# Spreading the dense residual pass over hops 1 and 2, and giving edgeless nodes many zero rows instead of one

A Trainium2 kernel in raw Bass, reviewed for correctness before it was run.

## The reference

~~~python
import numpy as np
import jax
import jax.numpy as jnp
def _softmax(x, axis=-1):
    return jax.nn.softmax(x, axis=axis)
def _gelu(x):
    return jax.nn.gelu(x, approximate=True)
def _silu(x):
    return jax.nn.silu(x)
def _sigmoid(x):
    return jax.nn.sigmoid(x)
def _layernorm(x, axis=-1, eps=1e-05):
    m = jnp.mean(x, axis=axis, keepdims=True)
    v = jnp.var(x, axis=axis, keepdims=True)
    return (x - m) / jnp.sqrt(v + eps)
def _scatter_add(tgt, idx, src, axis=0):
    return tgt.at[idx].add(src)
def _segment_sum(src, seg, n):
    return jax.ops.segment_sum(src, seg, n)
kernel_name = 'mk_gnn_preln_d1_gnn_r32_e59da9'
def setup_inputs(seed: int=0):
    np.random.seed(seed)
    _w = jnp.asarray
    def _rec_inputs():
        import jax
        import jax.numpy as jnp
        _gk = jax.random.key(seed)
        x = -0.0003713 + 1 * jax.random.normal(jax.random.fold_in(_gk, 1), (50000, 128), jnp.float32)
        src = jax.random.randint(jax.random.fold_in(_gk, 2), (25000,), 0, 50000, jnp.int32)
        dst = jax.random.randint(jax.random.fold_in(_gk, 3), (25000,), 0, 50000, jnp.int32)
        _o = jnp.argsort(dst, stable=True)
        src = src[_o]
        dst = dst[_o]
        edge_type_64 = jax.random.randint(jax.random.fold_in(_gk, 12), (25000,), 0, 64, jnp.int32)
        return (x, src, dst, edge_type_64)
    x, src, dst, edge_type_64 = _rec_inputs()
    def _L0_gnn_setup():
        import jax, jax.numpy as jnp
        import numpy as np
        N_HOPS = 3
        N_ENTITIES = 3125
        EMB = 128
        N_EDGES = 18750
        N_REL = 64
        key = jax.random.key(seed)
        k1, k2, k3, k4, k5, k6 = jax.random.split(key, 6)
        entity_emb = jax.random.normal(k1, (N_ENTITIES, EMB), dtype=jnp.float32)
        edge_emb = jax.random.normal(k2, (N_REL, EMB), dtype=jnp.float32)
        q_w = jax.random.normal(k3, (EMB, EMB), dtype=jnp.float32) * (1.0 / np.sqrt(EMB))
        k_w = jax.random.normal(k4, (EMB, EMB), dtype=jnp.float32) * (1.0 / np.sqrt(EMB))
        edge_index = jax.random.randint(k5, (2, N_EDGES), 0, N_ENTITIES, dtype=jnp.int64)
        edge_type = jax.random.randint(k6, (N_EDGES,), 0, N_REL, dtype=jnp.int64)
        return {'entity_emb': entity_emb, 'edge_emb': edge_emb, 'q_w': q_w, 'k_w': k_w, 'edge_index': edge_index, 'edge_type': edge_type, 'mess_dropout': 0}
    _L0_gnn_all = _L0_gnn_setup()
    _L0_gnn_in = {k: v for k, v in _L0_gnn_all.items() if k in ('edge_emb', 'q_w', 'k_w')}
    del _L0_gnn_all
    return {'x': x, 'src': src, 'dst': dst, 'edge_type_64': edge_type_64, 'L0_gnn_edge_emb': _L0_gnn_in['edge_emb'], 'L0_gnn_q_w': _L0_gnn_in['q_w'], 'L0_gnn_k_w': _L0_gnn_in['k_w']}
def reference(x, src, dst, edge_type_64, L0_gnn_edge_emb, L0_gnn_q_w, L0_gnn_k_w):
    import jax
    import jax.numpy as jnp
    def _L0_gnn_ref(entity_emb, edge_emb, q_w, k_w, edge_index, edge_type, mess_dropout):
        import jax, jax.numpy as jnp
        import numpy as np
        N_HOPS = 3
        N_ENTITIES = 3125
        EMB = 128
        N_EDGES = 18750
        N_REL = 64
        head = edge_index[0]
        tail = edge_index[1]
        rel = edge_emb[edge_type]
        n = entity_emb.shape[0]
        agg = entity_emb
        out = jnp.zeros_like(entity_emb)
        for _ in range(N_HOPS):
            h = agg[head]
            t = agg[tail]
            left = h @ q_w
            right = jnp.tanh(rel * t @ k_w)
            att = jnp.sum(left * right, axis=1)
            seg_max = jax.ops.segment_max(att, head, num_segments=n)
            e = jnp.exp(att - seg_max[head])
            seg_sum = jax.ops.segment_sum(e, head, num_segments=n)
            w = e / seg_sum[head]
            msg = w[:, None] * rel * t
            summed = jax.ops.segment_sum(msg, head, num_segments=n)
            cnt = jax.ops.segment_sum(jnp.ones_like(att), head, num_segments=n)
            agg = summed / jnp.maximum(cnt, 1.0)[:, None]
            norm = jnp.linalg.norm(agg, axis=1, keepdims=True)
            agg = agg / jnp.maximum(norm, 1e-12)
            out = out + agg + entity_emb
        return out
    edge_index = jnp.stack([src, dst])
    h = jnp.maximum(_layernorm(x, axis=-1), 0.0)
    x = x + _L0_gnn_ref(h, L0_gnn_edge_emb, L0_gnn_q_w, L0_gnn_k_w, edge_index, edge_type_64, 0)
    return x
_drawn_inputs = setup_inputs
def setup_inputs(seed=0):
    import zlib
    import numpy as np
    out = dict(_drawn_inputs(seed))
    spreads = {}
    factors = {}
    for name, (base, spread) in spreads.items():
        noise = np.random.default_rng([zlib.crc32(name.encode()), seed]).standard_normal(out[name].shape)
        drawn = base * np.exp(spread * noise) if base else spread * noise
        out[name] = jnp.asarray(drawn.astype(out[name].dtype))
    for name, factor in factors.items():
        out[name] = (out[name] * factor).astype(out[name].dtype)
    return out
~~~

## The kernel before

This version passed the check below.

Parts that the change does not touch are left out, as marked.

~~~python
from contextlib import ExitStack
import concourse.bass as bass
from concourse import mybir
F32 = mybir.dt.float32
I32 = mybir.dt.int32
U8 = mybir.dt.uint8
BF16 = mybir.dt.bfloat16
ALU = mybir.AluOpType
ACT = mybir.ActivationFunctionType
N, E, D, NREL = 50000, 25000, 128, 64
HOPS = 3
R = 125
DP = 129
NT = E // R
P = 128
NS = NT * P
GT = 4
NG = NT // GT
HT = NT // 2
HG = NG // 2
K = 4
GC = [0, 13, 26, 39, NG]
TC = [GT * g for g in GC]
Q = TC[1]
NTP = K * Q
CG = [GC[c + 1] - GC[c] for c in range(K)]
CT = [TC[c + 1] - TC[c] for c in range(K)]
TS = 5
RS = 4
NB = 5
LAG = NB + 1
DE = 16
NDE = 13
XE = 3
EROWS = P * DE
SC = 256
LOGN = 15
DC = 16
DX = 3
DROWS = P * DC
ZP, ZC, ZR = 80, 5375, 1075
NZ = N * DP // (ZP * ZC)
ND = -(-(N - NDE * EROWS) // DROWS)
BIG = 2.0e38
LOWEST = -1.0e38
EPS = 1e-5
PADKEY = 65536.0
NOSEG = 200.0
NTYPES_PAD = 64.0
LN_SUM, LN_DIF, LN_Q, LN_A, LN_Y, LN_RS, LN_NB = range(7)
LN_D2, LN_V, LN_VE = LN_A, LN_DIF, LN_Q
RSQRT_BITS = 1597463007.0
NPH = LOGN - 8
UNITS = [list(range(g, min(g + 2, GC[c + 1]))) for c in range(K) for g in range(GC[c], GC[c + 1], 2)]
NU = len(UNITS)
STEPS = [NU + 2, NG + 3, NG + 3]
LAST = K - 1
STAGES = 8
PLACES = [3, 2, 2]
READY_AT = [[[g in u for u in UNITS].index(True) + 2 for g in (GC[c + 1] - 1 for c in range(LAST))],
            [GC[c + 1] + 2 for c in range(LAST)], [GC[c + 1] + 2 for c in range(LAST)]]
PARTS = [26, 13, 13]
EVERY = [1, 1, 2]
COUNTS_AT = [2 + c for c in range(K)]
def place(h, i):
    return divmod(PLACES[h] - 1 + i, PLACES[h])
STAGE_AT = [{(READY_AT[h][c] + place(h, i)[0], place(h, i)[1]): (c, i) for c in range(LAST) for i in range(STAGES)}
            for h in range(HOPS)]
PARTS_AT = [[READY_AT[h][c] + place(h, STAGES - 1)[0] for c in range(LAST)] for h in range(HOPS)]
CARRY_AT = [[PARTS_AT[h][c] - (-CT[c] // PARTS[h]) for c in range(LAST)] for h in range(HOPS)]
# ... lines 71 to 86 left out
SUMS = [sums_by_step(h) for h in range(HOPS)]
def sums_at(h, s):
    return SUMS[h][s] if 0 <= s < STEPS[h] else range(0)
FILL, HOLD = 5, 2
def sums_left(h):
    return range(SUMS[h][-1].stop, GC[LAST])
def sums_mixed(h):
    return sums_left(h)[FILL:len(sums_left(h)) - HOLD]
def sums_held(h):
    return sums_left(h)[-HOLD:]
def sum_behind(h, i):
    return sums_left(h)[i:i + 1] if i < FILL else range(0)
def parts_left(h, j):
    mixed = sums_mixed(h)
    each = -(-CT[LAST] // len(mixed))
    n = j - mixed.start
    return range(min(n * each, CT[LAST]), min((n + 1) * each, CT[LAST]))
def gnn_kernel(nc, x, src, dst, etype, edge_emb, q_w, k_w, out):
    ctx = ExitStack()
    with ctx:
        def sb(name, shape, dt=F32):
            return ctx.enter_context(nc.sbuf_tensor(name, shape, dt))
        def sem(name):
            return ctx.enter_context(nc.semaphore(name))
        def dram(name, shape, dt=F32):
            return nc.dram_tensor(name, shape, dt, kind="Internal").ap()
        hs_d = dram("hs_d", [32768 + 128])
        vs_d = dram("vs_d", [32768])
        lid_d = dram("lid_d", [NTP * R], U8)
        typ_d = dram("typ_d", [NS], U8)
        ntab_d = dram("ntab_d", [N, DP])
        rel_d = dram("rel_d", [NG, P, GT * D])
        acc_d = dram("acc_d", [NG, P, GT * DP])
        agg_d = [dram(f"agg{k}_d", [GT + NS, DP]) for k in range(HOPS - 1)]
        rt = sb("rt", [P, NT, DP])
        segbc = sb("segbc", [P, NT, R], U8)
        tr = sb("tr", [P, TS * GT, DP])
        xr = sb("xr", [P, TS * GT, DP])
        relr = sb("relr", [P, RS * GT, D])
        hr = sb("hr", [P, RS * GT, D])
        turns = sb("turns", [P, 4 * GT, D])
        rtT, thT = turns[:, 0:2 * GT, :], turns[:, 2 * GT:4 * GT, :]
        wr = sb("wr", [P, 2 * GT, D])
        ohT = sb("ohT", [P, 2, GT * P])
        typ = sb("typ", [P, 2, GT * P], U8)
        junk = sb("junk", [P, GT, D], BF16)
# ... lines 133 to 141 left out
        lns = [sb(f"lns{u}", [P, 7, 4 * GT + DE]) for u in range(2)]
        dstats = stats[:, 0:DC, :]
        dlns = [ln[:, :, 0:DC] for ln in lns]
        minus1 = sb("minus1", [1, 1])
        onesr = sb("onesr", [1, P])
# ... lines 147 to 154 left out
        G_, WGF, WGB, GN, GNEG, WGFN, WGBN, GNNEG = range(8)
# ... lines 156 to 180 left out
        C_M, C_Z, C_D, C_F, C_ZS, C_G = range(6)
# ... lines 182 to 209 left out
        LS, LL, LF, LB, LSP = range(5)
# ... lines 211 to 213 left out
        whrow = erow[:, 4, :]
        lid8 = flat[0:Q, 44 * SC:45 * SC].bitcast(U8)[:, 0:K * R].rearrange("p (b r) -> p b r", b=K)
        ty8 = flat[0:HT, 47 * SC:47 * SC + 64].bitcast(U8).rearrange("p (b r) -> p b r", b=2)
        upper = flat[:, HT * DP:NT * DP]
        xe = [upper[:, w * DE * D:(w + 1) * DE * D].rearrange("p (n f) -> p n f", f=D) for w in range(XE)]
        he = upper[:, XE * DE * D:(XE + 1) * DE * D].rearrange("p (n f) -> p n f", f=D)
        zeros = upper[0:ZP, 0:ZR]
        xd = [hr[:, :, :], relr[:, :, :], turns[:, :, :]]
        hd = xr[:, 0:DC, 0:D]
        spare = ohT[:, :, :].rearrange("p u (t f) -> p (u t) f", f=D)
        base_in = [hr[:, w * GT:(w + 1) * GT, :] for w in range(2)]
        one_in = [hr[:, (2 + w) * GT:(3 + w) * GT, :] for w in range(2)]
        two_in = [spare[:, w * GT:(w + 1) * GT, :] for w in range(2)]
        ps = [ctx.enter_context(nc.psum_tensor(f"ps{i}", [P, GT, D], F32)) for i in range(8)]
        def bank(k):
            return ps[k][:, :, :].rearrange("p n f -> p (n f)")
        B_TR, B_KW, B_Z, B_REL, B_T, B_S = 0, 1, 2, 4, 5, 7
        S_LIN, S_ROW, S_CAR, S_W, S_FIX, S_COL = 0, 128, 328, 332, 200, 456
# ... lines 232 to 238 left out
        s_zero = sem("s_zero")
        s_zm = sem("s_zm")
        s_z = sem("s_z")
        s_qT = sem("s_qT")
        s_qTs = sem("s_qTs")
# ... lines 244 to 292 left out
        s_sc = [sem(f"s_sc{r}") for r in range(RS)]
        s_xd = [sem(f"s_xd{u}") for u in range(DX)]
        s_od = [sem(f"s_od{u}") for u in range(DX)]
        s_dln = sem("s_dln")
        s_dh = sem("s_dh")
        s_do = sem("s_do")
        s_num = sem("s_num")
        s_xe = [sem(f"s_xe{u}") for u in range(XE)]
        s_oe = [sem(f"s_oe{u}") for u in range(XE)]
# ... lines 302 to 304 left out
        SORT = [(k, m) for k in range(1, LOGN + 1) for m in range(k - 1, -1, -1)]
# ... lines 306 to 310 left out
            return buf[:, (g % n) * GT:(g % n + 1) * GT, 0:D]
        def ring_rows(buf, g, n):
            return flat2(buf[:, (g % n) * GT:(g % n + 1) * GT, :])
        def edge_rows(g):
            return rt[:, g * GT:(g + 1) * GT, 0:D]
        def slot_rows(table, g):
            return table[GT + g * GT * P:GT + (g + 1) * GT * P, :].rearrange("(p i) f -> p (i f)", p=P)
        def flat2(ap):
            return ap.rearrange("p n f -> p (n f)")
        def uses(g, n):
            return g // n + 1
        def slot_total(r, n):
            return len(range(r, NG, n))
        def t_value(h, g):
            r = g % TS
            if h == 0:
                return 2 * GT * 16 * uses(g, TS)
            return (2 + h - 1) * GT * 16 * slot_total(r, TS) + GT * 16 * uses(g, TS)
        def dense_rows(a, c):
            r0 = min(NDE * EROWS + c * DROWS, N - DROWS)
            return a[r0:r0 + DROWS, :].rearrange("(p j) f -> p j f", p=P)
        def early_rows(a, c):
            return a[c * EROWS:(c + 1) * EROWS, :].rearrange("(p j) f -> p j f", p=P)
        @block.sync
        def _(sp):
            sp.wait_ge(s_zero, 1)
            for t, a in zip(raws, (src, dst, etype)):
                sp.dma_start(t[0:HT, 0:2 * R], a[0:E].rearrange("(p c) -> p c", c=2 * R)).then_inc(s_ld, 16)
            sp.dma_start(qw[:, :], q_w[:, :]).then_inc(s_cl, 16)
            sp.dma_start(kw[:, :], k_w[:, :]).then_inc(s_cl, 16)
            sp.dma_start(emb[:, :], edge_emb[:, :]).then_inc(s_cl, 16)
            sp.wait_ge(s_zm, 1)
            sp.dma_start(agg_d[1][0:GT, :], zeros[0:GT, 0:DP]).then_inc(s_z, 16)
            zt = ntab_d.rearrange("n f -> (n f)").rearrange("(z p k c) -> z p k c", p=ZP, c=ZR, k=ZC // ZR)
            for z in range(NZ):
                sp.dma_start(zt[z], zeros.unsqueeze(1).to_broadcast([ZP, ZC // ZR, ZR])).then_inc(s_z, 16)
            sp.wait_ge(s_go, 1)
            sp.dma_start(hs_d[0:1].rearrange("(a b) -> a b", a=1), minus1[:, :]).then_inc(s_wr, 16)
            sp.dma_start(hs_d[1:32769].rearrange("(p c) -> p c", c=SC), kbuf[0]).then_inc(s_wr, 16)
            sp.dma_start(vs_d.rearrange("(p c) -> p c", c=SC), vbuf).then_inc(s_wr, 16)
            sp.wait_ge(s_wr, 48)
            sp.dma_start(heads, hs_d[1:E + 1].rearrange("(b q r) -> q b r", b=2, r=R)).then_inc(s_rd, 16)
# ... lines 353 to 368 left out
            def load_early(c):
                if c < NDE:
                    if c >= XE:
                        sp.wait_ge(s_oe[c % XE], 16 * (c // XE))
                    sp.dma_start(xe[c % XE], early_rows(x, c)).then_inc(s_xe[c % XE], 16)
            def store_early(c):
                sp.wait_ge(s_de, c + 1)
                sp.dma_start(early_rows(out, c), xe[c % XE]).then_inc(s_oe[c % XE], 16)
            sp.wait_ge(s_z, 16 * (NZ + 1))
            load_early(0)
            sp.dma_start(segbc[:, :, :].rearrange("p n f -> p (n f)"),
                         lid_d[0:E].rearrange("(a b) -> a b", a=1).broadcast_to([P, E])).then_inc(s_bc, 16)
            def load_x(c):
                if c < ND:
                    if c >= DX:
                        sp.wait_ge(s_od[c % DX], 16 * (c // DX))
                    sp.dma_start(xd[c % DX], dense_rows(x, c)).then_inc(s_xd[c % DX], 16)
            def store_out(c):
                sp.wait_ge(s_do, c + 1)
                if c == ND - 1:
                    sp.wait_ge(s_od[(c - 1) % DX], 16 * ((c - 1) // DX + 1))
                sp.dma_start(dense_rows(out, c), xd[c % DX]).then_inc(s_od[c % DX], 16)
            def carries(h, b):
                sp.wait_ge(s_fix, K * h + b + 1)
                for k in range(2):
                    sp.dma_start(rt[R + k:R + k + 1, TC[b]:TC[b + 1], 0:D], fxr[0:CT[b], k, :]).then_inc(s_cy[b], 16)
            def load_last(g):
                if g >= 2:
                    sp.wait_ge(s_ag, (HOPS - 1) * NG + g - 1)
                def rows_of(a):
                    return a.rearrange("p (i f) -> p i f", f=DP)[:, :, 0:D]
                sp.dma_start(base_in[g % 2], rows_of(acc_d[g])).then_inc(s_fl[g % 2], 16)
                sp.dma_start(one_in[g % 2], rows_of(slot_rows(agg_d[0], g))).then_inc(s_fl[g % 2], 16)
                sp.dma_start(two_in[g % 2], rows_of(slot_rows(agg_d[1], g))).then_inc(s_fl[g % 2], 16)
            def store_agg(h, g):
                sp.wait_ge(s_ag, h * NG + g + 1)
                if h == 0 and g % HG == 0:
                    sp.wait_ge(s_num, g // HG + 1)
                sp.dma_start(slot_rows(agg_d[h], g), flat2(rt[:, tiles(g), :])).then_inc(s_cs, 16)
            def sums(h, j):
                if h == HOPS - 1:
                    if j >= LAG - 2:
                        load_last(j - LAG + 2)
                else:
                    if j >= LAG:
                        store_agg(h, j - LAG)
            for h in range(HOPS):
                if h > 0:
                    sp.wait_ge(s_cs, 16 * NG * h)
                    for u in range(DX):
                        sp.wait_ge(s_od[u], 16 * len(range(u, ND, DX)))
                    def load_rel(g):
                        if g < NG:
                            if g >= RS:
                                sp.wait_ge(s_rt, h * NG + g - RS + 1)
                            sp.dma_start(flat2(ring(relr, g, RS)), rel_d[g]).then_inc(s_rl[g % RS], 16)
                    def load_agg(g):
                        if g < NG:
                            if g >= TS:
                                sp.wait_ge(s_att, h * NG + g - TS + 1)
                            sp.dma_start(ring_rows(xr, g, TS), slot_rows(agg_d[h - 1], g)).then_inc(s_lc[g % TS], 16)
                    for g in range(2):
                        load_rel(g)
                        load_agg(g)
                    load_rel(2)
                    load_rel(3)
                for s in range(STEPS[h]):
                    if h == 0:
                        load_early(s + 1)
                        if s + 1 < NU:
                            for g in UNITS[s + 1]:
                                load_types(g)
                        if 0 < s <= NU:
                            for g in UNITS[s - 1]:
                                sp.wait_ge(s_ac, g + 1)
                                sp.dma_start(acc_d[g], ring_rows(xr, g, TS)).then_inc(s_as[g % TS], 16)
                        if 0 < s <= NDE:
                            store_early(s - 1)
                        if s < NU:
                            for g in UNITS[s]:
                                sp.wait_ge(s_rele, g + 1)
                                sp.dma_start(rel_d[g], flat2(ring(relr, g, RS))).then_inc(s_rs[g % RS], 16)
                    else:
                        load_agg(s + 2)
                        load_rel(s + 4)
                    for c in range(LAST):
                        if s == CARRY_AT[h][c]:
                            carries(h, c)
                    for j in sums_at(h, s - 1):
                        sums(h, j)
                if h == 0:
                    for r in range(RS):
# ... lines 461 to 463 left out
                    sp.wait_ge(s_att, NG)
                    for c in range(DX):
                        load_x(c)
                for j in sums_left(h)[:-HOLD]:
                    sums(h, j)
                carries(h, LAST)
                for j in (*sums_held(h), *range(GC[LAST], NG)):
                    sums(h, j)
                if h < HOPS - 1:
                    for g in range(NG - LAG, NG):
                        store_agg(h, g)
                    if h == 0:
                        for c in range(ND):
                            store_out(c)
                            load_x(c + DX)
                else:
                    for g in range(NG - LAG + 2, NG):
                        load_last(g)
            for r in range(RS):
                sp.wait_ge(s_sc[r], 2 * 16 * GT * slot_total(r, RS))
            for u in range(XE):
                sp.wait_ge(s_oe[u], 16 * len(range(u, NDE, XE)))
        @block.gpsimd
        def _(pool):
            G = nc.gpsimd
            def pool_wait(sem_, value):
                pool.wait_ge(sem_, value)
                pool.sem_inc(s_pace, 1)
            G.memset(ident[:, :], 1.0).then_inc(s_const, 1)
            G.iota(pcol[:, :], pattern=[[0, 1]], base=0, channel_multiplier=1,
                   allow_small_or_imprecise_dtypes=True).then_inc(s_const, 1)
            pool.wait_ge(s_const, 2)
            G.affine_select(ident[:, :], ident[:, :], pattern=[[1, P]], base=0, channel_multiplier=-1,
                            compare_op=ALU.is_equal, fill=0.0).then_inc(s_const, 1)
            for k in range(1, 8):
                G.iota(sgn[k], pattern=[[0, SC >> (k + 1)], [-2, 2], [0, 1 << k]], base=1, channel_multiplier=0,
                       allow_small_or_imprecise_dtypes=True).then_inc(s_const, 1)
            G.iota(pbits[:, 8:9], pattern=[[0, 1]], base=0, channel_multiplier=1).then_inc(s_const, 1)
            G.memset(zeros, 0.0).then_inc(s_zm, 1)
            def fetch(row, n, table, idx, done):
                G.indirect_dma_start(out=row, out_offset=None, in_=table[:, :],
                                     in_offset=bass.IndirectOffsetOnAxis(ap=idx[:, n:n + 1], axis=0)).then_inc(done, 16)
            def number(b):
                G.iota(rt[:, b * HT:(b + 1) * HT, D:D + 1].rearrange("p (g i) f -> p g (i f)", i=GT), pattern=[[GT * P, HG], [1, GT]],
                       base=GT + b * HG * GT * P, channel_multiplier=GT, allow_small_or_imprecise_dtypes=True).then_inc(s_num, 1)
            def scatter(h, g, table, width):
                pool_wait(s_ag, h * NG + g + 1)
                for t in range(GT):
                    n = g * GT + t
                    G.indirect_dma_start(out=table[:, :], out_offset=bass.IndirectOffsetOnAxis(ap=lidx[:, n:n + 1], axis=0),
                                         in_=rt[:, n, 0:width], in_offset=None, bounds_check=N - 1,
                                         oob_is_err=False).then_inc(s_sc[g % RS], 16)
            pool_wait(s_idx, 1)
            for g in range(NG):
                if g >= TS:
                    pool_wait(s_rt, g - TS + 1)
                    pool_wait(s_as[g % TS], 16 * (g // TS))
                for t in range(GT):
                    k = (g % TS) * GT + t
                    fetch(tr[:, k, 0:D], g * GT + t, x, tidx, s_t[g % TS])
                    fetch(xr[:, k, 0:D], g * GT + t, x, hidx, s_t[g % TS])
                if g == HG + TS:
                    number(0)
            pool_wait(s_z, 16 * (NZ + 1))
            pool_wait(s_num, 1)
            for g in range(NG):
                if g == 8:
                    pool_wait(s_rt, NG)
                    number(1)
                if g == HG:
                    pool_wait(s_num, 2)
                scatter(0, g, ntab_d, DP)
            for r in range(RS):
                pool_wait(s_sc[r], 16 * GT * slot_total(r, RS))
            for g in range(NG):
                if g >= TS:
                    pool_wait(s_rt, NG + g - TS + 1)
                for t in range(GT):
                    fetch(tr[:, (g % TS) * GT + t, :], g * GT + t, ntab_d, tidx, s_t[g % TS])
            pool_wait(s_cs, 2 * 16 * NG)
            for g in range(NG):
                if g >= TS:
                    pool_wait(s_rt, 2 * NG + g - TS + 1)
                for t in range(GT):
                    fetch(tr[:, (g % TS) * GT + t, :], g * GT + t, agg_d[1], tidx, s_t[g % TS])
            for u in range(DX):
                pool_wait(s_od[u], 16 * len(range(u, ND, DX)))
            for u in range(XE):
                pool_wait(s_oe[u], 16 * len(range(u, NDE, XE)))
            for g in range(NG):
                scatter(2, g, out, D)
        @block.vector
        def _(dve):
            V = nc.vector
# ... lines 558 to 575 left out
            ch.join()
            def layer_norm(st, ln, n, s_out, between=()):
                between = list(between)
                def step(ins):
# ... lines 580 to 595 left out
                for k in range(3):
                    to = LN_RS if y == LN_Y else LN_Y
                    step(V.scalar_tensor_tensor(L(LN_A), L(y), -0.5, L(y), ALU.mult, ALU.mult))
                    step(V.tensor_tensor(L(LN_A), L(LN_A), L(LN_VE), ALU.mult))
                    step(V.scalar_tensor_tensor(L(to), L(LN_A), 1.5, L(y), ALU.add, ALU.mult))
                    y = to
                V.scalar_tensor_tensor(L(LN_NB), L(LN_SUM), -0.5, L(LN_RS), ALU.mult, ALU.mult).then_inc(s_out, 1)
                for work in between:
                    work()
            def dense_out(c, t):
                dve.wait_ge(s_dh, DC * c + t + 1)
                ins = V.scalar_tensor_tensor(xd[c % DX][:, t, :], hd[:, t, :], 3.0, xd[c % DX][:, t, :], ALU.mult, ALU.add)
                if t == DC - 1:
                    ins.then_inc(s_do, 1)
            def dense(c):
                dve.wait_ge(s_xd[c % DX], 16 * (c // DX + 1))
                for t in range(DC):
                    ch.note(V.bn_stats(dstats[:, t, :], xd[c % DX][:, t, :]))
                    if c > 0:
                        dense_out(c - 1, t)
                ch.join()
                layer_norm(dstats, dlns[c % 2], DC, s_dln)
            dve.wait_ge(s_const, 11)
            for k in range(8):
                ch.note(V.tensor_scalar(pbits[:, k:k + 1], pbits[:, 8:9], k, 1, ALU.logical_shift_right, ALU.bitwise_and))
            ch.note(V.tensor_copy(sgn7, sgn[7]))
            ch.join()
            ch.note(V.tensor_scalar(sgnp[:, 0:8], pbits[:, 0:8], -2.0, 1.0, ALU.mult, ALU.add))
# ... lines 624 to 676 left out
            assert at == 0
            dve.wait_ge(s_vx, len(SORT))
            dve.sem_inc(s_go, 1)
            segs = [0]
# ... lines 681 to 806 left out
            def softmax(h, b, stage):
# ... lines 808 to 854 left out
                elif stage == 7:
                    answered()
                    columns(wcol, b)
                    ch.note(V.tensor_tensor(wfl[:, 0:n, 0], wcol[:, part], mfl[:, 0, part], ALU.mult))
                    V.tensor_tensor(wfl[:, 0:n, 1], wcol[:, part], mfl[:, 1, part], ALU.mult).then_inc(s_wf, 1)
            def carries(h, b):
                n, here = CT[b], slice(TC[b], TC[b + 1])
# ... lines 862 to 893 left out
            def norms(h, i):
# ... lines 895 to 903 left out
                ch(V.scalar_tensor_tensor(nsc[0:R, :], y, 1e12, invc[0:R, i * NB * GT:(i + 1) * NB * GT], ALU.min, ALU.mult))
            def scale(h, j):
                u = j % NB
                if h < HOPS - 1:
# ... lines 908 to 934 left out
            def types_hot(g):
                dve.wait_ge(s_ty[g % 2], 16 * (g // 2 + 1))
                if g >= 2:
                    dve.wait_ge(s_rel, g - 1)
                V.tensor_scalar(ohT[0:NREL, g % 2, :], typ[0:NREL, g % 2, :], pcol[0:NREL, :], None, ALU.is_equal).then_inc(s_oh, 1)
            def product(h, g, between=()):
                between = list(between)
                if h == 0:
                    if g == HG:
                        for u in range(XE):
                            dve.wait_ge(s_oe[u], 16 * len(range(u, NDE, XE)))
                    dve.wait_ge(s_rele, g + 1)
                else:
# ... lines 948 to 967 left out
            def scores(h, g):
                left, n = (hr, RS) if h == 0 else (xr, TS)
                wide = h > 0 and g < GC[LAST]
                chunk = [g < end for end in GC[1:]].index(True)
                def score(t):
                    if t == 0:
                        dve.wait_ge(s_zz, h * NG + g + 1)
# ... lines 975 to 990 left out
            for h in range(HOPS):
                for s in range(STEPS[h]):
                    if h == 0:
# ... lines 994 to 1004 left out
                        for t in range(DE):
                            if s < NDE:
                                ch.note(V.bn_stats(stats[:, 4 * GT + t, :], xe[s % XE][:, t, :]))
                            if 0 < s <= NDE:
                                early_out(s - 1, t)
                        softmax(0, *stage_at(0, s, 1))
                        for i, g in enumerate(unit):
                            dve.wait_ge(s_t[g % TS], t_value(0, g))
                            for t in range(GT):
                                j = (g % TS) * GT + t
                                ch.note(V.bn_stats(stats[:, i * GT + t, :], tr[:, j, 0:D]))
                                ch.note(V.bn_stats(stats[:, (2 + i) * GT + t, :], xr[:, j, 0:D]))
                        ch.join()
                        between = []
                        for g in older:
                            between += scores(0, g)
                        if unit:
                            layer_norm(stats, lns[s % 2], 4 * GT + (DE if s < NDE else 0), s_ln, between)
                        else:
                            for work in between:
                                work()
                        softmax(0, *stage_at(0, s, 2))
                    else:
                        weigh = [work for j in sums_at(h, s) for work in weights(h, j)]
                        score = scores(h, s - 3) if s >= 3 else []
                        if s < NG and weigh:
                            product(h, s, weigh)
                        elif s < NG:
                            product(h, s, score)
                            score = []
                        else:
                            for work in weigh:
                                work()
                        softmax(h, *stage_at(h, s, 0))
                        for work in score:
                            work()
                        softmax(h, *stage_at(h, s, 1))
                    for c in range(LAST):
                        if s == CARRY_AT[h][c]:
                            carries(h, c)
                    for j in sums_at(h, s):
                        if h == 0:
                            sums(h, j)
                        else:
                            scaled(h, j)
                    if h == 0 and s in COUNTS_AT:
                        inverse_counts(COUNTS_AT.index(s))
                for i in range(STAGES):
                    softmax(h, LAST, i)
# ... lines 1054 to 1058 left out
                for j in (*sums_held(h), *range(GC[LAST], NG)):
                    sums(h, j)
                scale(h, NG - LAG)
                norms(h, NG // NB - 1)
                for j in range(NG - NB, NG):
                    scale(h, j)
                if h == 0:
                    for c in range(ND):
                        dense(c)
                    for t in range(DC):
                        dense_out(ND - 1, t)
                if h < HOPS - 1:
                    dve.wait_ge(s_ag, h * NG + GC[LAST] + 1)
                    to_pe()
                    ch(V.tensor_copy(ucol[:, LAST - 1:LAST], col(LAST)))
                    for b in range(LAST - 2, -1, -1):
                        ch(V.tensor_tensor(ucol[:, b:b + 1], ucol[:, b + 1:b + 2], col(1 + b), ALU.subtract))
# ... lines 1076 to 1080 left out
        def _(act):
            A = nc.scalar
            act.wait_ge(s_qT, 1)
            A.copy(qwT[:, 0:D], ps[7][:, 0, :]).then_inc(s_qTs, 1)
            act.wait_ge(s_vb, 1)
            turns = 0
            for step, (k, m) in enumerate(SORT):
                v = vT if m > 7 else vbuf
                if k > 8 and m in (k - 1, 7):
                    turns += 1
                    act.wait_ge(s_xv, turns)
                    A.copy(v, bank(1)[:, 0:SC]).then_inc(s_vl, 1)
                    act.wait_ge(s_vl, turns)
                elif step > 0:
                    act.wait_ge(s_vx, step)
                A.copy(vold, v).then_inc(s_vc, 1)
            def relu_rows(ln, n0, src_, dst_, n, done):
                for t in range(n):
                    A.activation(dst_[:, t, :], src_[:, t, :], ACT.Relu, bias=ln[:, LN_NB, n0 + t:n0 + t + 1],
                                 scale=ln[:, LN_RS, n0 + t:n0 + t + 1]).then_inc(done, 1)
            def turned(h, g):
                act.wait_ge(s_rtT, h * NG + g + 1)
                if h * NG + g >= 2:
                    act.wait_ge(s_rg, h * NG + g - 1)
                A.copy(rtT[:, (g % 2) * GT:(g % 2 + 1) * GT, :], ps[B_TR][:, :, :]).then_inc(s_rtTs, 1)
            def tanh(h, g):
                act.wait_ge(s_rg, h * NG + g + 1)
                if h * NG + g >= 2:
                    act.wait_ge(s_zz, h * NG + g - 1)
                A.activation(thT[:, (g % 2) * GT:(g % 2 + 1) * GT, :], ps[B_KW][:, :, :], ACT.Tanh).then_inc(s_th, 1)
            def related(g):
                act.wait_ge(s_rel, g + 1)
                if g >= RS:
                    act.wait_ge(s_rs[g % RS], 16 * (g // RS))
                    act.wait_ge(s_rt, g - RS + 1)
                A.copy(ring(relr, g, RS), ps[B_REL][:, :, :]).then_inc(s_rele, 1)
            def dense(c):
                act.wait_ge(s_dln, c + 1)
                if c > 0:
                    act.wait_ge(s_do, c)
                relu_rows(dlns[c % 2], 0, xd[c % DX], hd, DC, s_dh)
            def exps(h, b):
                act.wait_ge(s_exp, K * h + b + 1)
                if b > 0:
                    A.activation(cell[:, C_F:C_F + 1], cell[:, C_D:C_D + 1], ACT.Exp)
                A.activation(seg_x[0:CT[b], :], seg_x[0:CT[b], :], ACT.Exp).then_inc(s_expd, 1)
            def sums(h, j):
                n0 = h * NG + j
                act.wait_ge(s_T, n0 + 1)
                if j >= 2 * NB and j % NB == 0:
                    act.wait_ge(s_ag, n0 - 2 * NB + 1)
                if n0 > 0:
                    act.wait_ge(s_sq, GT * n0)
                for t in range(GT):
                    n = j * GT + t
                    k = (j % NB) * GT + t
                    A.activation(sqj[0:R, t, :], ps[B_T + j % 2][0:R, t, :], ACT.Square, scale=invc[0:R, n:n + 1],
                                 accum_out=ssq[0:R, j // NB % 2, k:k + 1]).then_inc(s_sq, 1)
                A.copy(edge_rows(j)[0:R], ps[B_T + j % 2][0:R, :, :]).then_inc(s_nr, 1)
            for h in range(HOPS):
                for s in range(STEPS[h]):
                    if h == 0:
# ... lines 1143 to 1146 left out
                        for i in range(2):
                            if i < len(old):
                                tanh(0, old[i])
                            if i < len(unit):
                                related(unit[i])
                        if unit:
                            act.wait_ge(s_ln, s + 1)
                            if s >= 2:
                                act.wait_ge(s_att, UNITS[s - 2][-1] + 1)
                            for i, g in enumerate(unit):
                                relu_rows(lns[s % 2], i * GT, ring(tr, g, TS), ring(tr, g, TS), GT, s_lh)
                                relu_rows(lns[s % 2], (2 + i) * GT, ring(xr, g, TS), ring(hr, g, RS), GT, s_lh)
                        if stage_at(0, s, 2)[1] == 3:
                            exps(0, stage_at(0, s, 2)[0])
                        if s < NDE:
                            if s > 0:
                                act.wait_ge(s_de, s)
                            relu_rows(lns[s % 2], 4 * GT, xe[s % XE], he, DE, s_he)
                    else:
                        if s < NG:
                            turned(h, s)
                        if stage_at(h, s, 0)[1] == 3:
                            exps(h, stage_at(h, s, 0)[0])
                        if 1 <= s <= NG:
                            tanh(h, s - 1)
                    for j in sums_at(h, s - 1):
                        sums(h, j)
                for j in sums_left(h)[:2]:
                    sums(h, j)
                exps(h, LAST)
                for j in (*sums_left(h)[2:], *range(GC[LAST], NG)):
                    sums(h, j)
                if h == 0:
                    for c in range(ND):
                        dense(c)
        @block.tensor
        def _(pe):
            T = nc.tensor
            pe.wait_ge(s_const, 3)
            pe.wait_ge(s_cl, 48)
            T.transpose(ps[7][:, 0, :], qw[:, :], ident[:, :]).then_inc(s_qT, 1)
# ... lines 1188 to 1222 left out
            T.matmul(bank(5)[:, 0:2 * NT], onesr[:, :], erow[:, WGF:WGB + 1, :].rearrange("p k n -> p (k n)"), start=True, stop=True)
            T.matmul(bank(6)[:, 0:NT], onesr[:, :], erow[:, G_, :], start=True, stop=True).then_inc(s_segp, 1)
            def ends(b):
                n = CT[b]
# ... lines 1227 to 1245 left out
            def keys(h, g):
                pe.wait_ge(s_rtTs, h * NG + g + 1)
                if h * NG + g > 0:
                    pe.wait_ge(s_th, h * NG + g)
                T.matmul(bank(B_KW), kw[:, :], flat2(rtT[:, (g % 2) * GT:(g % 2 + 1) * GT, :]), start=True, stop=True).then_inc(s_rg, 1)
            def back(h, g):
                wide = h > 0 and g < GC[LAST]
# ... lines 1253 to 1299 left out
            def sums(h, j):
                if j in GC:
                    pe.wait_ge(s_cy[GC.index(j)], 32 * (h + 1))
                pe.wait_ge(s_w, h * NG + j + 1)
                if h * NG + j >= 2:
# ... lines 1305 to 1308 left out
            for h in range(HOPS):
# ... lines 1310 to 1352 left out
                if h < HOPS - 1:
# ... lines 1354 to 1357 left out
                    asked()
                    T.matmul(bank(B_S)[:, S_COL + K:S_COL + K + LAST], qw[:, :], ucol[:, :], start=True, stop=True).then_inc(s_segp, 1)
_INS = ['x', 'src', 'dst', 'edge_type_64', 'L0_gnn_edge_emb', 'L0_gnn_q_w', 'L0_gnn_k_w']
def kernel(**inputs):
# ... lines 1362 to 1367 left out
    for name in _INS:
        a = _np.ascontiguousarray(inputs[name])
        arrays[f"in_{name}_dram"] = a
        args.append(nc.dram_tensor(f"in_{name}_dram", a.shape, _mybir.dt.from_np(a.dtype), kind="ExternalInput").ap())
    args.append(nc.dram_tensor("out_0_dram", (50000, 128), _mybir.dt.float32, kind="ExternalOutput").ap())
# ... lines 1373 to 1376 left out
~~~

## The change

The dense pass writes x + 3·relu(layernorm(x)) for every node. It used to run as 13 early chunks plus a long burst after hop 0. Here 5 chunks stay early, 12 stay in the burst, and 8 move into idle steps of hops 1 and 2, using `hr` for the rows and `ohT` and `wr` for the normalised values. The zero template for `ntab_d` now carries an index in its last column, so nodes without a segment point at 2500 different zero rows of `agg_d[1]` rather than all at row 0. Slot numbers and `slot_rows` move up to start at `ZROWS` to match.

~~~diff
--- before.py
+++ after.py
@@ -29,19 +29,22 @@
 RS = 4
 NB = 5
 LAG = NB + 1
 DE = 16
-NDE = 13
+NDE = 5
 XE = 3
 EROWS = P * DE
 SC = 256
 LOGN = 15
 DC = 16
 DX = 3
 DROWS = P * DC
-ZP, ZC, ZR = 80, 5375, 1075
-NZ = N * DP // (ZP * ZC)
+ZP, ZT, NZ = 100, 25, 10
+ZK = N // (NZ * ZP * ZT)
+ZROWS = ZP * ZT
 ND = -(-(N - NDE * EROWS) // DROWS)
+LATE_AT = [1, 7, 13, 19]
+NDB = ND - (HOPS - 1) * len(LATE_AT)
 BIG = 2.0e38
 LOWEST = -1.0e38
 EPS = 1e-5
 PADKEY = 65536.0
@@ -100,8 +103,12 @@
     mixed = sums_mixed(h)
     each = -(-CT[LAST] // len(mixed))
     n = j - mixed.start
     return range(min(n * each, CT[LAST]), min((n + 1) * each, CT[LAST]))
+def late_at(h, s):
+    return range(0) if s not in LATE_AT else range(NDB + (h - 1) * len(LATE_AT) + LATE_AT.index(s), ND)[:1]
+def room_of(c):
+    return (c % DX, c // DX + 1) if c < NDB else (0, len(range(0, NDB, DX)) + c - NDB + 1)
 def gnn_kernel(nc, x, src, dst, etype, edge_emb, q_w, k_w, out):
     ctx = ExitStack()
     with ctx:
         def sb(name, shape, dt=F32):
@@ -116,9 +123,9 @@
         typ_d = dram("typ_d", [NS], U8)
         ntab_d = dram("ntab_d", [N, DP])
         rel_d = dram("rel_d", [NG, P, GT * D])
         acc_d = dram("acc_d", [NG, P, GT * DP])
-        agg_d = [dram(f"agg{k}_d", [GT + NS, DP]) for k in range(HOPS - 1)]
+        agg_d = [dram(f"agg{k}_d", [ZROWS + NS, DP]) for k in range(HOPS - 1)]
         rt = sb("rt", [P, NT, DP])
         segbc = sb("segbc", [P, NT, R], U8)
         tr = sb("tr", [P, TS * GT, DP])
         xr = sb("xr", [P, TS * GT, DP])
@@ -216,11 +223,16 @@
         ty8 = flat[0:HT, 47 * SC:47 * SC + 64].bitcast(U8).rearrange("p (b r) -> p b r", b=2)
         upper = flat[:, HT * DP:NT * DP]
         xe = [upper[:, w * DE * D:(w + 1) * DE * D].rearrange("p (n f) -> p n f", f=D) for w in range(XE)]
         he = upper[:, XE * DE * D:(XE + 1) * DE * D].rearrange("p (n f) -> p n f", f=D)
-        zeros = upper[0:ZP, 0:ZR]
+        zeros = upper[0:ZP, 0:ZT * DP]
         xd = [hr[:, :, :], relr[:, :, :], turns[:, :, :]]
         hd = xr[:, 0:DC, 0:D]
+        late = [ohT[:, :, :].rearrange("p u (t f) -> p (u t) f", f=D), wr[:, :, :]]
+        def dense_x(c):
+            return xd[room_of(c)[0]]
+        def dense_h(c, t):
+            return hd[:, t, :] if c < NDB else late[t // (DC // 2)][:, t % (DC // 2), :]
         spare = ohT[:, :, :].rearrange("p u (t f) -> p (u t) f", f=D)
         base_in = [hr[:, w * GT:(w + 1) * GT, :] for w in range(2)]
         one_in = [hr[:, (2 + w) * GT:(3 + w) * GT, :] for w in range(2)]
         two_in = [spare[:, w * GT:(w + 1) * GT, :] for w in range(2)]
@@ -313,9 +325,9 @@
             return flat2(buf[:, (g % n) * GT:(g % n + 1) * GT, :])
         def edge_rows(g):
             return rt[:, g * GT:(g + 1) * GT, 0:D]
         def slot_rows(table, g):
-            return table[GT + g * GT * P:GT + (g + 1) * GT * P, :].rearrange("(p i) f -> p (i f)", p=P)
+            return table[ZROWS + g * GT * P:ZROWS + (g + 1) * GT * P, :].rearrange("(p i) f -> p (i f)", p=P)
         def flat2(ap):
             return ap.rearrange("p n f -> p (n f)")
         def uses(g, n):
             return g // n + 1
@@ -338,13 +350,13 @@
                 sp.dma_start(t[0:HT, 0:2 * R], a[0:E].rearrange("(p c) -> p c", c=2 * R)).then_inc(s_ld, 16)
             sp.dma_start(qw[:, :], q_w[:, :]).then_inc(s_cl, 16)
             sp.dma_start(kw[:, :], k_w[:, :]).then_inc(s_cl, 16)
             sp.dma_start(emb[:, :], edge_emb[:, :]).then_inc(s_cl, 16)
-            sp.wait_ge(s_zm, 1)
-            sp.dma_start(agg_d[1][0:GT, :], zeros[0:GT, 0:DP]).then_inc(s_z, 16)
-            zt = ntab_d.rearrange("n f -> (n f)").rearrange("(z p k c) -> z p k c", p=ZP, c=ZR, k=ZC // ZR)
+            sp.wait_ge(s_zm, 2)
+            sp.dma_start(agg_d[1][0:ZROWS, :].rearrange("(p r) f -> p (r f)", p=ZP), zeros).then_inc(s_z, 16)
+            zt = ntab_d.rearrange("n f -> (n f)").rearrange("(z p k c) -> z p k c", z=NZ, p=ZP, k=ZK)
             for z in range(NZ):
-                sp.dma_start(zt[z], zeros.unsqueeze(1).to_broadcast([ZP, ZC // ZR, ZR])).then_inc(s_z, 16)
+                sp.dma_start(zt[z], zeros.unsqueeze(1).to_broadcast([ZP, ZK, ZT * DP])).then_inc(s_z, 16)
             sp.wait_ge(s_go, 1)
             sp.dma_start(hs_d[0:1].rearrange("(a b) -> a b", a=1), minus1[:, :]).then_inc(s_wr, 16)
             sp.dma_start(hs_d[1:32769].rearrange("(p c) -> p c", c=SC), kbuf[0]).then_inc(s_wr, 16)
             sp.dma_start(vs_d.rearrange("(p c) -> p c", c=SC), vbuf).then_inc(s_wr, 16)
@@ -378,22 +390,22 @@
             load_early(0)
             sp.dma_start(segbc[:, :, :].rearrange("p n f -> p (n f)"),
                          lid_d[0:E].rearrange("(a b) -> a b", a=1).broadcast_to([P, E])).then_inc(s_bc, 16)
             def load_x(c):
-                if c < ND:
-                    if c >= DX:
-                        sp.wait_ge(s_od[c % DX], 16 * (c // DX))
-                    sp.dma_start(xd[c % DX], dense_rows(x, c)).then_inc(s_xd[c % DX], 16)
+                u, n = room_of(c)
+                if n > 1:
+                    sp.wait_ge(s_od[u], 16 * (n - 1))
+                sp.dma_start(dense_x(c), dense_rows(x, c)).then_inc(s_xd[u], 16)
             def store_out(c):
                 sp.wait_ge(s_do, c + 1)
-                if c == ND - 1:
-                    sp.wait_ge(s_od[(c - 1) % DX], 16 * ((c - 1) // DX + 1))
-                sp.dma_start(dense_rows(out, c), xd[c % DX]).then_inc(s_od[c % DX], 16)
+                sp.dma_start(dense_rows(out, c), dense_x(c)).then_inc(s_od[room_of(c)[0]], 16)
             def carries(h, b):
                 sp.wait_ge(s_fix, K * h + b + 1)
                 for k in range(2):
                     sp.dma_start(rt[R + k:R + k + 1, TC[b]:TC[b + 1], 0:D], fxr[0:CT[b], k, :]).then_inc(s_cy[b], 16)
             def load_last(g):
+                if g == 0:
+                    sp.wait_ge(s_od[0], 16 * room_of(ND - 1)[1])
                 if g >= 2:
                     sp.wait_ge(s_ag, (HOPS - 1) * NG + g - 1)
                 def rows_of(a):
                     return a.rearrange("p (i f) -> p i f", f=DP)[:, :, 0:D]
@@ -415,9 +427,9 @@
             for h in range(HOPS):
                 if h > 0:
                     sp.wait_ge(s_cs, 16 * NG * h)
                     for u in range(DX):
-                        sp.wait_ge(s_od[u], 16 * len(range(u, ND, DX)))
+                        sp.wait_ge(s_od[u], 16 * (len(range(u, NDB, DX)) + (h - 1) * len(LATE_AT) * (u == 0)))
                     def load_rel(g):
                         if g < NG:
                             if g >= RS:
                                 sp.wait_ge(s_rt, h * NG + g - RS + 1)
@@ -431,8 +443,9 @@
                         load_rel(g)
                         load_agg(g)
                     load_rel(2)
                     load_rel(3)
+                    load_x(late_at(h, LATE_AT[0])[0])
                 for s in range(STEPS[h]):
                     if h == 0:
                         load_early(s + 1)
                         if s + 1 < NU:
@@ -450,8 +463,13 @@
                                 sp.dma_start(rel_d[g], flat2(ring(relr, g, RS))).then_inc(s_rs[g % RS], 16)
                     else:
                         load_agg(s + 2)
                         load_rel(s + 4)
+                        for c in late_at(h, s - 4):
+                            store_out(c)
+                        for c in late_at(h, s + 1):
+                            if s > 0:
+                                load_x(c)
                     for c in range(LAST):
                         if s == CARRY_AT[h][c]:
                             carries(h, c)
                     for j in sums_at(h, s - 1):
@@ -472,11 +490,12 @@
                 if h < HOPS - 1:
                     for g in range(NG - LAG, NG):
                         store_agg(h, g)
                     if h == 0:
-                        for c in range(ND):
+                        for c in range(NDB):
                             store_out(c)
-                            load_x(c + DX)
+                            if c + DX < NDB:
+                                load_x(c + DX)
                 else:
                     for g in range(NG - LAG + 2, NG):
                         load_last(g)
             for r in range(RS):
@@ -499,14 +518,17 @@
                 G.iota(sgn[k], pattern=[[0, SC >> (k + 1)], [-2, 2], [0, 1 << k]], base=1, channel_multiplier=0,
                        allow_small_or_imprecise_dtypes=True).then_inc(s_const, 1)
             G.iota(pbits[:, 8:9], pattern=[[0, 1]], base=0, channel_multiplier=1).then_inc(s_const, 1)
             G.memset(zeros, 0.0).then_inc(s_zm, 1)
+            pool.wait_ge(s_zm, 1)
+            G.iota(zeros.rearrange("p (r f) -> p r f", f=DP)[:, :, D], pattern=[[1, ZT]], base=0, channel_multiplier=ZT,
+                   allow_small_or_imprecise_dtypes=True).then_inc(s_zm, 1)
             def fetch(row, n, table, idx, done):
                 G.indirect_dma_start(out=row, out_offset=None, in_=table[:, :],
                                      in_offset=bass.IndirectOffsetOnAxis(ap=idx[:, n:n + 1], axis=0)).then_inc(done, 16)
             def number(b):
                 G.iota(rt[:, b * HT:(b + 1) * HT, D:D + 1].rearrange("p (g i) f -> p g (i f)", i=GT), pattern=[[GT * P, HG], [1, GT]],
-                       base=GT + b * HG * GT * P, channel_multiplier=GT, allow_small_or_imprecise_dtypes=True).then_inc(s_num, 1)
+                       base=ZROWS + b * HG * GT * P, channel_multiplier=GT, allow_small_or_imprecise_dtypes=True).then_inc(s_num, 1)
             def scatter(h, g, table, width):
                 pool_wait(s_ag, h * NG + g + 1)
                 for t in range(GT):
                     n = g * GT + t
@@ -546,9 +568,9 @@
                     pool_wait(s_rt, 2 * NG + g - TS + 1)
                 for t in range(GT):
                     fetch(tr[:, (g % TS) * GT + t, :], g * GT + t, agg_d[1], tidx, s_t[g % TS])
             for u in range(DX):
-                pool_wait(s_od[u], 16 * len(range(u, ND, DX)))
+                pool_wait(s_od[u], 16 * (room_of(ND - 1)[1] if u == 0 else len(range(u, NDB, DX))))
             for u in range(XE):
                 pool_wait(s_oe[u], 16 * len(range(u, NDE, XE)))
             for g in range(NG):
                 scatter(2, g, out, D)
@@ -603,18 +625,21 @@
                 for work in between:
                     work()
             def dense_out(c, t):
                 dve.wait_ge(s_dh, DC * c + t + 1)
-                ins = V.scalar_tensor_tensor(xd[c % DX][:, t, :], hd[:, t, :], 3.0, xd[c % DX][:, t, :], ALU.mult, ALU.add)
+                ins = V.scalar_tensor_tensor(dense_x(c)[:, t, :], dense_h(c, t), 3.0, dense_x(c)[:, t, :], ALU.mult, ALU.add)
                 if t == DC - 1:
                     ins.then_inc(s_do, 1)
-            def dense(c):
-                dve.wait_ge(s_xd[c % DX], 16 * (c // DX + 1))
+            def dense_stats(c):
+                u, n = room_of(c)
+                dve.wait_ge(s_xd[u], 16 * n)
                 for t in range(DC):
-                    ch.note(V.bn_stats(dstats[:, t, :], xd[c % DX][:, t, :]))
-                    if c > 0:
+                    ch.note(V.bn_stats(dstats[:, t, :], dense_x(c)[:, t, :]))
+                    if 0 < c < NDB:
                         dense_out(c - 1, t)
                 ch.join()
+            def dense(c):
+                dense_stats(c)
                 layer_norm(dstats, dlns[c % 2], DC, s_dln)
             dve.wait_ge(s_const, 11)
             for k in range(8):
                 ch.note(V.tensor_scalar(pbits[:, k:k + 1], pbits[:, 8:9], k, 1, ALU.logical_shift_right, ALU.bitwise_and))
@@ -1028,18 +1053,29 @@
                         weigh = [work for j in sums_at(h, s) for work in weights(h, j)]
                         score = scores(h, s - 3) if s >= 3 else []
                         if s < NG and weigh:
                             product(h, s, weigh)
+                        elif late_at(h, s - 1):
+                            product(h, s)
                         elif s < NG:
                             product(h, s, score)
                             score = []
                         else:
                             for work in weigh:
                                 work()
                         softmax(h, *stage_at(h, s, 0))
+                        if late_at(h, s - 1):
+                            c, = late_at(h, s - 1)
+                            layer_norm(dstats, dlns[c % 2], DC, s_dln, score)
+                            score = []
                         for work in score:
                             work()
                         softmax(h, *stage_at(h, s, 1))
+                        for c in late_at(h, s):
+                            dense_stats(c)
+                        for c in late_at(h, s - 3):
+                            for t in range(DC):
+                                dense_out(c, t)
                     for c in range(LAST):
                         if s == CARRY_AT[h][c]:
                             carries(h, c)
                     for j in sums_at(h, s):
@@ -1062,12 +1098,12 @@
                 norms(h, NG // NB - 1)
                 for j in range(NG - NB, NG):
                     scale(h, j)
                 if h == 0:
-                    for c in range(ND):
+                    for c in range(NDB):
                         dense(c)
                     for t in range(DC):
-                        dense_out(ND - 1, t)
+                        dense_out(NDB - 1, t)
                 if h < HOPS - 1:
                     dve.wait_ge(s_ag, h * NG + GC[LAST] + 1)
                     to_pe()
                     ch(V.tensor_copy(ucol[:, LAST - 1:LAST], col(LAST)))
@@ -1113,13 +1149,16 @@
                 if g >= RS:
                     act.wait_ge(s_rs[g % RS], 16 * (g // RS))
                     act.wait_ge(s_rt, g - RS + 1)
                 A.copy(ring(relr, g, RS), ps[B_REL][:, :, :]).then_inc(s_rele, 1)
-            def dense(c):
-                act.wait_ge(s_dln, c + 1)
-                if c > 0:
-                    act.wait_ge(s_do, c)
-                relu_rows(dlns[c % 2], 0, xd[c % DX], hd, DC, s_dh)
+            def dense(c, part):
+                if part[0] == 0:
+                    act.wait_ge(s_dln, c + 1)
+                    if c > 0:
+                        act.wait_ge(s_do, c)
+                for t in part:
+                    A.activation(dense_h(c, t), dense_x(c)[:, t, :], ACT.Relu, bias=dlns[c % 2][:, LN_NB, t:t + 1],
+                                 scale=dlns[c % 2][:, LN_RS, t:t + 1]).then_inc(s_dh, 1)
             def exps(h, b):
                 act.wait_ge(s_exp, K * h + b + 1)
                 if b > 0:
                     A.activation(cell[:, C_F:C_F + 1], cell[:, C_D:C_D + 1], ACT.Exp)
@@ -1168,18 +1207,22 @@
                         if stage_at(h, s, 0)[1] == 3:
                             exps(h, stage_at(h, s, 0)[0])
                         if 1 <= s <= NG:
                             tanh(h, s - 1)
+                        for c in late_at(h, s - 2):
+                            dense(c, range(DC // 2))
+                        for c in late_at(h, s - 3):
+                            dense(c, range(DC // 2, DC))
                     for j in sums_at(h, s - 1):
                         sums(h, j)
                 for j in sums_left(h)[:2]:
                     sums(h, j)
                 exps(h, LAST)
                 for j in (*sums_left(h)[2:], *range(GC[LAST], NG)):
                     sums(h, j)
                 if h == 0:
-                    for c in range(ND):
-                        dense(c)
+                    for c in range(NDB):
+                        dense(c, range(DC))
         @block.tensor
         def _(pe):
             T = nc.tensor
             pe.wait_ge(s_const, 3)
~~~

## The check

The check is the build for the chip, then a run in the instruction-level simulator with its race detector on. The run must end, and the outputs must be finite and agree with the reference within bounds. The ways it can end:

A. it passes
B. a data race: two accesses to the same memory (SBUF, PSUM or DRAM) that nothing orders, a PSUM bank conflict among them
C. a semaphore race: a wait that different increments can meet, or an increment or clear that is not ordered with a wait and can change what the wait sees
D. deadlock or hang: instructions wait on each other for ever, whether the build finds the cycle, the simulator stops, or the run times out
E. NaN or inf turns up in an output or on the way
F. wrong values: finite, but they differ from the reference by more than the check allows
G. a read of memory that was never written or still holds another tile's data, or an access out of bounds
H. the build refuses the kernel: no space, an operand or instruction that the hardware rules do not allow, or a check of the builder such as low-precision accumulation
I. the chip stops the program with an error

## The review, before the run

**Constants.** `ND` is ceil(39760/2048) = 20 and `NDB` = 12, so chunks 12–15 fall in hop 1 and 16–19 in hop 2. `ZK` = 2, and 10·100·2·3225 = 6,450,000 = N·DP, so the zero view fits exactly.

**`hr` as the only late row buffer.** `room_of` maps late chunks to room 0, uses 5 to 12.
- `load_x(12)` waits `s_od[0]` ≥ 64, which is chunks 0, 3, 6 and 9.
- Each later load waits for the preceding store.
- The hop 2 preamble waits 16·(4+4) = 128.
- `load_last(0)` waits 192 before it overwrites `hr` and `ohT`, and the pool's last scatter waits the same. Twelve stores give exactly 192.
- Visible hop 1 and 2 scores read `xr`, not `hr`.

**Step order for a chunk at L.**
- SP loads at L−1, or in the hop preamble for L=1.
- DVE takes statistics at L and normalises at L+1.
- ACT does half at L+2 and half at L+3.
- DVE adds at the end of L+3, and SP stores at L+4.

Each wait points to an equal or earlier step. SP at L+4 needs `s_do` from DVE's L+3. That needs ACT's L+3, which needs products, rel rows and head rows requested earlier. For L=19 the store is issued at step 23, before that step's sums. `load_last(0)` comes only at sum j=4, so SP does not wait for its own later store.

**Moved scores.** At steps 2, 8, 14 and 20 scores run inside `layer_norm`, after `softmax(h, *stage_at(h, s, 0))`. Chunk 0's stages lie at steps 15 to 19, so none falls on those steps. Scores after softmax already happen when `weigh` is non-empty.

**`ohT` and `wr`.** Visible code uses `ohT` for hop 0's types and for `two_in`. ACT saw `s_rel` for every group in `related` before hop 1. `wr` appears only in left-out code, most likely as the weight ring for the sums. ACT waits `s_T` for all 50 groups of a hop, so earlier PE reads are finished. The last late use is step 22. `CARRY_AT` is 15+4+4 = 23, so weights should start no earlier. DVE reads `wr` at the end of 22, ahead of those writes, with `ch` joins between.

**`s_dln`, `s_dh`, `s_do`.** They count 1, 16 and 1 per chunk across all 20, in order. `act.wait_ge(s_do, c)` guards the shared destination. `dlns[c % 2]` is rewritten two chunks later, after DVE has waited for all its readers.

**Overlapping rows.** Chunk 19 is clamped to row 47952 and overlaps chunk 18. The dropped explicit wait is replaced: `load_x(19)` waits for store 18, and store 19 follows on the same engine.

**Zero template.** The memset and iota on GpSimd have `pool.wait_ge(s_zm, 1)` between them, as the Trainium skill's GPSIMD page asks when Pool instructions depend on each other across cores. SP waits for 2. The template now covers columns 0–3224 of `upper`, so it reaches into `xe[1]`, but `s_z` ≥ 176 (11 transfers) precedes `load_early(0)`. Visible sort views end by 48·256 = 12288, below `upper` at 12900.

**Indices.** Unscattered rows hold 25p + r, 0 to 2499, and `agg_d[1]` has zeros there. Slots run from 2500 to 28099 in a 28100-row table, matching `number`'s new base. These are exact in fp32. The nonzero last column of a zero row is outside the features. The unwritten head of `agg_d[0]` is never read.

**Early part.** `NDE`=5 gives 2, 2 and 1 stores per `s_oe`, and every waiter derives its count. The path without early work already ran after step 13.

**Build.** No new SBUF. The `late` views are [128, 8, 128] each, and the iota pattern of 25 matches its output.

**Least trust.** `wr`, because its users and the exact first step of the sums are left out; an unseen use before step 23 would be a race. Next is an unseen sort buffer between columns 13975 and 16125.

A 0.80, B 0.08, C 0.02, D 0.03, E 0.01, F 0.03, G 0.01, H 0.02, I 0.00

Forecast: A.

## The result

The version passed the check. It also gave the right result on a Trainium2 chip.

## Which parts matter

Each of these was run through the same check:

- the change without its part at lines 476 to 550 (from `for c in range(ND):`) of the kernel before: deadlocked ("DeadlockException: Deadlock detected! / simulate(): machine quiescent with 56 timeline(s) still parked — deadlock: /   core 0 I-1376: parked on SemWait { wait: SyncWait { sync_type: semaphore, id: 117, ant_name: Some("s_idx"), wait_mode: sem_ge_imm, wait_value: Some(1), wait_reg: None }, receive_overhead_ns: 8 }")
- the change without its part at lines 1066 to 1181 (from `for c in range(ND):`) of the kernel before: deadlocked ("DeadlockException: Deadlock detected! / simulate(): machine quiescent with 33 timeline(s) still parked — deadlock: /   core 0 I-11614: parked on SemWait { wait: SyncWait { sync_type: semaphore, id: 184, ant_name: Some("s_xd0"), wait_mode: sem_ge_imm, wait_value: Some(80), wait_reg: None }, receive_overhead_ns: 7 }")

## Why

The late chunks put new work on buffers and semaphores that the hops already use. What holds it together is one counting rule, `room_of`, which SP, Pool, DVE and ACT all read.

**The row buffer `hr`.** Late chunks 12 to 19 all use room 0, as uses 5 to 12.
- `load_x` waits `sp.wait_ge(s_od[u], 16 * (n - 1))`, so a load needs the previous store complete: 64 for chunk 12, 176 for chunk 19.
- At most one load is therefore in flight on `s_xd[0]`, and `dve.wait_ge(s_xd[u], 16 * n)` cannot be met by a different load.
- With a wait one use lower, `load_x` itself would no longer ask for the previous store (not run).

**Deciding run for the burst.** The run without the part at lines 1066 to 1181 puts DVE's and ACT's loops back to `ND`.
- After hop 0, DVE then calls `dense(12)`. `room_of(12)` is (0, 5), so it waits `s_xd0` for 80, the value in the message.
- Chunks 0, 3, 6 and 9 supply 64. The fifth increment is `load_x(12)` in SP's hop 1 preamble.
- In SP's code order `store_out(11)` comes before that preamble, and it waits `s_do` for 12.
- `dense_stats(11)` issued `dense_out(10)`, so `s_do` reaches 11. `if 0 < c < NDB` issues nothing for c = 12, and the closing `dense_out(NDB - 1, t)` is absent in that run.
- So DVE waits for SP and SP waits for DVE. In the full change the loop stops at `NDB`, the closing loop finishes chunk 11, and both go on.

**Deciding run for the zero template.** The run without the part at lines 476 to 550 drops the second Pool write, an `iota` that increments `s_zm`.
- `memset` alone brings `s_zm` to 1, while SP stands at `sp.wait_ge(s_zm, 2)`.
- That wait comes before SP's `s_go` wait and its transfers of the sorted keys. Pool is parked later in its own order, at `pool_wait(s_idx, 1)`.
- The lines that increment `s_idx` are not printed, so the link from SP to `s_idx` is inferred. The message names one wait, on `s_idx` for 1, without its engine; among the printed lines only Pool's matches it.
- With the `iota` present the count is 2, and SP reads a finished template.

**Template storage.** `zeros` now reaches into `xe[1]`. `sp.wait_ge(s_z, 16 * (NZ + 1))` asks for all 11 transfers, 176, before `load_early(0)`. Waiting for a smaller count could let the load overwrite bytes still being read (not run).

**Indices.** The template holds 25p + r, at most 2499. `number` and `slot_rows` both start at `ZROWS`, and the last slot is 28099 in a table of 28100 rows. Moving only one of the two would send gathers to wrong rows (not run).

**End of hop 2.** `load_last(0)` and Pool's final scatter both wait 192 on `s_od[0]`, which is twelve stores. They guard `hr`, `ohT` and the late rows of `out`. For the overlap of chunks 18 and 19, `load_x(19)` waits for store 18, and store 19 follows on the same engine.

**Late normalised rows.** ACT writes `ohT` at L+2 and `wr` at L+3. DVE reads both at the end of L+3, after `dve.wait_ge(s_dh, DC * c + t + 1)`. The last is step 22; the first carry of chunk 0 is at step 23.

**Not settled.** Each partial run removes several parts together and shows only its first stop. The users of `wr` in the sums are not printed, so its safety rests on the passing run with the race detector on. No run shows the gain in time.

## On a chip

This version was also run on a Trainium2 chip and gave the right result, so nothing in its values is left open for these inputs. One good run does not show the margin of each wait: the DMA page of the Trainium skill says a DMA's semaphore guarantees landed data only at its full count. The code waits for whole counts at the places traced above.

## The review in hindsight

The forecast was right. What decided it was counting `room_of` through to 64, 128 and 192 and placing each chunk's work by step. `room_of` also gives the 80 in the message of the burst run; the other partial run turns on the count of `s_zm`, not on these counts.

Three details were loose. The review says that at "steps 2, 8, 14 and 20 scores run inside `layer_norm`". At step 2 the line `score = scores(h, s - 3) if s >= 3 else []` gives an empty list, so no scores run there.

It also says the wait between the memset and the `iota` is what the skill asks for dependences across Pool cores. Both instructions write the same partitions and the `iota` has no input, so that cross-core rule is not what the wait answers. The wait orders the two writes to the last column, and no run shows that it can be left out; the count of 2 is what SP needs.

Finally, the review did not work out the hop 0 hand-over, where `0 < c < NDB` and `dense_out(NDB - 1, t)` together deliver the twelve increments of `s_do`, the last of them from the closing loop. The partial run shows that this place can stop the kernel. The naming of `wr` as the least certain place was fair.

## What to carry to other kernels

When a loop is split so that part of its trips run later, find every engine that runs the loop and check that all of them stop at the same trip. Then check that the last trip before the split still gets its final step, since a software pipeline can finish trip c inside trip c+1, as this one does. When a wait is raised because a producer gains a second instruction, check that the second increment exists: here its absence stopped a partial run, and the wait in the message was not the raised one.
